# A change to a kernel

A Trainium2 kernel in raw Bass. Each change is traced through the code before it is run; then its result is given, and at the end why.

## The inputs

From the reference program:

~~~python
kernel_name = 'mk_audio_tower_d1_tok_audfeat512_r4_2a58a2'
~~~

The reference program's inputs, by name, type and shape:

~~~text
x: float32 [128, 750, 32]
L0_tok_W: float32 [512, 128]
L0_tok_b: float32 [128]
L0_attn_Wq: float32 [8, 128, 64]
L0_attn_Wk: float32 [8, 128, 64]
L0_attn_Wv: float32 [8, 128, 128]
L0_attn_Wlt: float32 [1024, 128]
L0_ffn_Wr: float32 [128, 8]
L0_ffn_br: float32 [8]
L0_ffn_W1: float32 [8, 128, 512]
L0_ffn_b1: float32 [8, 512]
L0_ffn_W2: float32 [8, 512, 128]
L0_ffn_b2: float32 [8, 128]
~~~

## The kernel

This version passes the check below. Parts that the changes do not touch are left out, as marked.

~~~python
from contextlib import ExitStack
import concourse.bass as bass
from concourse import mybir
ALU = mybir.AluOpType
ACT = mybir.ActivationFunctionType
F32 = mybir.dt.float32
F32R = mybir.dt.float32r
I32 = mybir.dt.int32
AX_X = mybir.AxisListType.X
P = 128
B, L, FEAT = 128, 750, 32
PATCH, STRIDE = 16, 8
S = (L - PATCH) // STRIDE + 1
D = 128
H, E = 8, 64
NE, FF = 8, 512
FC = FF // P
EPS = 1e-5
T = B * S
# ... lines 20 to 25 left out
HH = H // 2
UN = 2 * GB
WARM = 4
LAG_S, LAG_T, LAG_TK, LAG_M, LAG_V = 1, 2, 3, 4, 8
CT = 512
NCH = T // CT
RT = CT // P
NT = T // P
TURNS = 4
LAG_P = 2
HL = 6
AC = H * D // P
LW = D + NE + 1
ROWW = D + 2
TT = 512
TR = TT // P
ROOM = T + TT
TILES = 2 * T // TT + NE - 1
SPARE_ROW = NE * ROOM
SPARE = NE - 1
SORTED_ROWS = SPARE_ROW + SPARE * TT
CEIL = -(-SPARE * TR * ROWW // D)
Y_ROWS = 2 * T + (NE + SPARE) * TT
EARLY = 12
WIDE = 32
BY_TENSOR = tuple(range(3, 23, 4))
TBANKS = 4
LOWS, HIGHS = 3, 2
HT = TT // 2
STAR = 5
HALVES = 7
UNITS = T // HT
PAIRED = 2 * HALVES
FULLS = TILES - STAR - HALVES
SEGS = 2 * NE
XRING = 6
WRING = 3
W1B = 2 * FF
WB = FC * 2 * D
SETUP = 9
REST = TILES - STAR
UNROLLED = 4 * XRING
HALF_TILES = tuple(STAR + 1 + 2 * i for i in range(HALVES))
# ... lines 69 to 74 stand in the diff
        return
    eng.wait_ge(sem, value)
def back(g, k, lag):
    k -= lag
    while k < 0:
        g, k = g - 1, k + UN
    return g, k
def rows_of_tile(n):
    return HT // P if isinstance(n, int) and n in HALF_TILES else TR
def results_sent(n):
    if isinstance(n, int):
        return 16 * sum(rows_of_tile(m) for m in range(n % 2, n + 1, 2))
    return None
SHORT = 16 * HALVES * (TR - HT // P)
def prepared(g, k):
    return UN * (g - 1) + k - 3 if isinstance(g, int) and g < WARM else -1
def exists(g):
    return not isinstance(g, int) or 0 <= g < NG
def build(nc, x, tok_w, tok_b, wq, wk, wv, wlt, wr, br, w1, b1, w2, b2, out):
    ax_dram = nc.dram_tensor("ax_scratch", (T * H * D,), F32, kind="Internal").ap()
    h_dram = nc.dram_tensor("h_scratch", (D, T), F32, kind="Internal").ap()
    sorted_dram = nc.dram_tensor("sorted_scratch", (SORTED_ROWS, ROWW), F32, kind="Internal").ap()
    y_dram = nc.dram_tensor("y_scratch", (Y_ROWS, D), F32, kind="Internal").ap()
    h_turns = h_dram.rearrange("d (r t) -> d r t", r=RT)
    ax_in = ax_dram.rearrange("(b f h i) -> b f h i", f=D, h=H, i=S)
    ax_rows = ax_dram.rearrange("(t c) -> t c", c=H * D)
    x_rows = x.rearrange("b l f -> b (l f)")
    with ExitStack() as ctx, nc.allow_non_contiguous_dma("biases once"):
        def sb(name, shape, dt=F32, stack=ctx):
            return stack.enter_context(nc.sbuf_tensor(name, shape, dt))
        def sem(name):
            return ctx.enter_context(nc.semaphore(name))
        ident = sb("ident", [P, P])
        center = sb("center", [P, P])
        average = sb("average", [P, 1])
        ones = sb("ones", [P, P])
        turnw = sb("turnw", [D, LW])
        before, wrc = turnw[:, 0:P], turnw[:, D:LW]
        closing = ExitStack()
        ylt = sb("ylt", [P, EARLY - 8, RT, D], stack=closing)
        closing.close()
        listing = ExitStack()
        holds = sb("holds", [1, NE, UNITS], stack=listing)
# ... lines 118 to 132 left out
        wlt_h = sb("wlt_h", [P, AC, D], F32R)
        wlt_l = sb("wlt_l", [P, AC, D], F32R)
        wlt_f = sb("wlt_f", [P, AC - HL, D])
        last = ExitStack()
        ywide = sb("ywide", [P, WIDE, RT, D], stack=last)
        last.close()
# ... lines 139 to 143 left out
        w2raw, w2split = (t[:].rearrange("p e (c h d) -> p e c h d", c=FC, h=2) for t in (w2room, w2s))
# ... lines 145 to 152 left out
        hid_h = sb("hid_h", [P, FC, TT], F32R, stack=hidden)
        hid_l = sb("hid_l", [P, FC, TT], F32R, stack=hidden)
        hidden.close()
        arow0 = sb("arow0", [P, RT, H * D])
        raw = arow0[:].rearrange("p r n -> p (r n)")
        hch0 = sb("hch0", [D, CT])
        first = ExitStack()
        tokw = sb("tokw", [P, 2 * KC, D], stack=first)
        tokb = sb("tokb", [D, 1], stack=first)
        pair_h = sb("pair_h", [D, H, D], F32R, stack=first)
        pair_l = sb("pair_l", [D, H, D], F32R, stack=first)
        wv_h = sb("wv_h", [D, H, D], F32R, stack=first)
        wv_l = sb("wv_l", [D, H, D], F32R, stack=first)
# ... lines 166 to 180 left out
        z = sb("z", [D, GB, H, S], stack=first)
# ... lines 182 to 190 left out
        mix_h, mix_l = (mix_room[:, j * H * GT:(j + 1) * H * GT].rearrange("d (h b i) -> d h b i", h=H, b=GB)
# ... lines 192 to 195 left out
        w1last_a = w2room[:].rearrange("p e n -> p (e n)")[:, 2 * H * GT:2 * H * GT + NE // 2 * FF]
        w1last = (w1last_a, w1last_b[:])
        wv_raw = val[:].rearrange("d a b h i -> d (a b h i)")[:, 0:H * D].rearrange("d (h f) -> d h f", h=H)
# ... lines 199 to 206 left out
        arow = [arow0, sb("arow1", [P, RT, H * D], stack=second)]
# ... lines 208 to 210 left out
        aT_f = sb("aT_f", [P, AC - HL, CT], stack=second)
# ... lines 212 to 233 left out
        blank = sb("blank", [P, 2, TR, ROWW], stack=second)
        spare_rows = h1tok[:, NT - CEIL:NT].rearrange("p n d -> p (n d)")[:, 0:SPARE * TR * ROWW].rearrange(
            "p (k r w) -> p k r w", k=SPARE, r=TR)
# ... lines 237 to 252 left out
        tin = sb("tin", [P, XRING, TR, ROWW], stack=third)
        w2t = sb("w2t", [P, WRING, WB], F32R, stack=third)
        x_both = sb("x_both", [D, 2, 2, TT], F32R, stack=third)
        x_h, x_l = x_both[:, :, 0], x_both[:, :, 1]
        yT = sb("yT", [D, 2, TT], stack=third)
        ytok = sb("ytok", [P, 2, TR, D], stack=third)
        third.close()
        fourth = ExitStack()
        sb("tile_room", [P, 2 * W1B + WRING * WB + XRING * TR * ROWW + 6 * TT + 2 * TR * D], stack=fourth)
        yearly = sb("yearly", [P, 8, RT, D], stack=fourth)
        early = [room[:, s] for room, n in ((yearly, 8), (ylt, EARLY - 8)) for s in range(n)]
        low_in = early + [ywide[:, s] for s in range(NCH - EARLY)]
        high_in = [ywide[:, s] for s in range(NCH - EARLY, WIDE)]
        high_in += early[0:NCH - len(high_in)]
        fourth.close()
        bank = [ctx.enter_context(nc.psum_tensor(f"bank{i}", [P, 512], F32))[:] for i in (0, 1)]
        pair_ps = ctx.enter_context(nc.psum_tensor("pair_ps", [P, 1024], F32))
        bank += [pair_ps[:, 0:512], pair_ps[:, 512:1024]]
        bank += [ctx.enter_context(nc.psum_tensor(f"bank{i}", [P, 512], F32))[:] for i in (4, 5, 6, 7)]
        front_ps, score_ps, probT_ps, mix_ps, val_ps = bank[0:2], bank[2:4], bank[4:6], bank[6], bank[7]
        opening_x, opening_z = ((front_ps[1], bank[2]), (bank[4], bank[5])), (front_ps[1], bank[2], bank[3], bank[4])
        turn_ps, proj_ps, count_ps = (bank[0], bank[1], bank[4], bank[7]), bank[6], bank[5]
        hl_ps = pair_ps[:].rearrange("p (a n) -> p a n", a=2)[:, :, 0:2 * LW].rearrange("p a (b w) -> p a b w", b=2)
        tok_ps = [hl_ps[:, r // 2, r % 2, 0:D] for r in range(RT)]
        xt_ps, hid_ps, y_ps, yt_ps = bank[0], (bank[1], bank[4], bank[7], bank[2]), (bank[6], bank[5]), bank[3]
        sum_ps = hid_ps
        ws_small, ws_tok, ws_qk, ws_v, ws_lt, ws_1 = (sem(n) for n in (
            "ws_small", "ws_tok", "ws_qk", "ws_v", "ws_lt", "ws_1"))
        ws_2 = [sem(f"ws_2_{e}") for e in range(NE)]
        cs = sem("cs")
        qkT_done, qkT_kept, pair_done, pair_kept = (sem(n) for n in ("qkT_done", "qkT_kept", "pair_done", "pair_kept"))
        split_v, split_lt, high_kept, low_kept, split_c = (sem(n) for n in (
            "split_v", "split_lt", "high_kept", "low_kept", "split_c"))
        ws_b1, ws_last, w1_based, ws_b2 = (sem(n) for n in ("ws_b1", "ws_last", "w1_based", "ws_b2"))
        x_in = [sem("x_in0"), sem("x_in1")]
        hp_kept = sem("hp_kept")
        xT_done, xT_kept, h_done, h_kept, h_out = (sem(n) for n in ("xT_done", "xT_kept", "h_done", "h_kept", "h_out"))
        htok_done, sixes_kept, moments_kept, var_kept, xcent_kept, rstd_kept, xtok_kept = (sem(n) for n in (
            "htok_done", "sixes_kept", "moments_kept", "var_kept", "xcent_kept", "rstd_kept", "xtok_kept"))
        xnT_kept, xnh_kept, xnl_kept, xn_done, xtokh_kept, xtokl_kept = (sem(n) for n in (
            "xnT_kept", "xnh_kept", "xnl_kept", "xn_done", "xtokh_kept", "xtokl_kept"))
        z_done, z_kept = sem("z_done"), sem("z_kept")
        score_done, peak_kept, cent_kept, exp_kept, total_kept, inv_kept = (sem(n) for n in (
            "score_done", "peak_kept", "cent_kept", "exp_kept", "total_kept", "inv_kept"))
        prob_kept, probT_done, probTh_kept, probTl_kept = (sem(n) for n in (
            "prob_kept", "probT_done", "probTh_kept", "probTl_kept"))
        mix_done, mixh_kept, mixl_kept, val_done, val_kept = (sem(n) for n in (
            "mix_done", "mixh_kept", "mixl_kept", "val_done", "val_kept"))
        val_out = [sem("val_out0"), sem("val_out1")]
        a_in = [sem("a_in0"), sem("a_in1")]
        h_in = [sem("h_in0"), sem("h_in1")]
        aT_done, aTh_kept, aTl_kept, proj_done, h1_kept = (sem(n) for n in (
            "aT_done", "aTh_kept", "aTl_kept", "proj_done", "h1_kept"))
        wrc_done, wrc_kept, lean_kept, square_kept, var2_kept, rstd2_kept, shift_kept = (sem(n) for n in (
            "wrc_done", "wrc_kept", "lean_kept", "square_kept", "var2_kept", "rstd2_kept", "shift_kept"))
        route, mask_kept, gap_kept, gapexp_kept, count_done, posi_kept = (sem(n) for n in (
            "route", "mask_kept", "gap_kept", "gapexp_kept", "count_done", "posi_kept"))
        trow_kept, res_done, res_kept, goal_kept = (sem(n) for n in (
            "trow_kept", "res_done", "res_kept", "goal_kept"))
        scattered = [sem("scattered0"), sem("scattered1")]
        passed, padi_kept, table_set, ready_kept = (sem(n) for n in (
            "passed", "padi_kept", "table_set", "ready_kept"))
        table, pads_in, spares_in = (sem(n) for n in ("table", "pads_in", "spares_in"))
        tile_in = [sem(f"tile_in{i}") for i in range(XRING)]
        w1_in = [sem("w1_in0"), sem("w1_in1")]
        w2_in = [sem(f"w2_in{i}") for i in range(WRING)]
        xt_done, xh_kept, xl_kept = (sem(n) for n in ("xt_done", "xh_kept", "xl_kept"))
        hid_done, hidh_kept, hidl_kept, part_done = (sem(n) for n in ("hid_done", "hidh_kept", "hidl_kept", "part_done"))
        yT_kept, yt_done, ytok_kept = (sem(n) for n in ("yT_kept", "yt_done", "ytok_kept"))
        y_out = [sem("y_out0"), sem("y_out1")]
        low_landed = [sem(f"low_landed{i}") for i in range(-(-NCH // LOWS))]
        high_landed = [sem(f"high_landed{i}") for i in range(-(-NCH // HIGHS))]
        dve_low, dve_sum, pe_low, pe_sum, pe_sum_kept, real_kept, out_sent = (sem(n) for n in (
            "dve_low", "dve_sum", "pe_low", "pe_sum", "pe_sum_kept", "real_kept", "out_sent"))
        Z_FIRST = {6: 9, 7: 11}
        Z_MID = {2: 5, 3: 7, 5: 8}
        Z_THEN = {1: 4, 2: 6, 6: 10}
        NR = 25
        block = ctx.enter_context(nc.Block())
        mm = nc.tensor.matmul
        def three(dst, wh, wl, vh, vl, start, stop):
            mm(dst, wh, vh, start=start, stop=False)
            mm(dst, wh, vl, start=False, stop=False)
            return mm(dst, wl, vh, start=False, stop=stop)
        def steps_first(eng, step):
            for g in range(WARM):
                for k in range(UN):
                    step(g, k, g // 2, g % 2)
            with eng.Fori(WARM // 2, NG // 2 - 1) as i:
                for q in (0, 1):
                    for k in range(UN):
                        step(2 * i + q, k, i, q)
            for g in (NG - 2, NG - 1):
                for k in range(UN):
                    step(g, k, NG // 2 - 1, g % 2)
            for k in range(LAG_V):
                step(NG, k, NG // 2, 0)
        def steps_second(eng, chunk):
# ... lines 351 to 354 left out
            with eng.Fori(NE // 2, (NCH - 3) // 2) as i:
                chunk(2 * i + 1, i, 1, True)
                chunk(2 * i + 2, i + 1, 0, True)
            chunk(NCH - 2, (NCH - 3) // 2, 1, True)
            chunk(NCH - 1, (NCH - 1) // 2, 0, False)
        def tiles(eng, step):
            for n in range(UNROLLED):
                step(n, n // XRING, n % XRING)
            with eng.Fori(UNROLLED // XRING, (TILES - 2) // XRING) as i:
                for q in range(XRING):
                    step(XRING * i + q, i, q)
            for n in range((TILES - 2) // XRING * XRING, TILES + 1):
                step(n, n // XRING, n % XRING)
        def landed_with(c, together):
            return 16 * min(together, NCH - c // together * together)
        def is_tile(n):
            return not isinstance(n, int) or 0 <= n < TILES
        def pool_waits(*waits):
            for sm, v in waits:
                at_least(nc.gpsimd, sm, v)
            nc.gpsimd.sem_inc(passed, 1)
        def lay_pads(eng, experts):
            eng.wait_ge(padi_kept, 1)
            for e in experts:
                row = eng.value_load(padi[0:1, e:e + 1], min_val=e * ROOM, max_val=e * ROOM + T)
                eng.dma_start(sorted_dram[bass.ds(row, TT), :].rearrange("(p r) w -> p r w", p=P),
                              blank[:, e // (NE // 2)]).then_inc(pads_in, 16)
        def first_part_computed(eng):
            eng.wait_ge(h_out, 16 * NG)
            eng.wait_ge(val_kept, H * NG)
        def first_part_over(eng):
            eng.wait_ge(h_out, 16 * NG)
            for half in (0, 1):
                eng.wait_ge(val_out[half], 16 * NG)
        @block.sync
        def _(sp):
            def load_x(g, i, q):
                at_least(sp, xT_done, KC * (g - 1))
                if isinstance(g, int):
                    src = x_rows[g * GB:(g + 1) * GB, 0:NROW * ROW]
                else:
                    src = x_rows[bass.ds(g * GB, GB), 0:NROW * ROW]
                sp.dma_start(xin[:, q], src.rearrange("b (r c) -> r b c", c=ROW)).then_inc(x_in[q], 16)
            def store_h(g):
                at_least(sp, hp_kept, g + 1)
                n = GT // RT
                dst = h_turns[:, :, g * n:(g + 1) * n] if isinstance(g, int) else h_turns[:, :, bass.ds(g * n, n)]
                sp.dma_start(dst, hP[:]).then_inc(h_out, 16)
            def load_a(c, i, q):
                at_least(sp, aT_done, AC * (c - 1))
                if isinstance(c, int):
                    rows, cols = ax_rows[c * CT:(c + 1) * CT, :], h_turns[:, :, c * P:(c + 1) * P]
                else:
                    rows, cols = ax_rows[bass.ds(c * CT, CT), :], h_turns[:, :, bass.ds(c * P, P)]
                sp.dma_start(arow[q][:], rows.rearrange("(p r) n -> p r n", p=P)).then_inc(a_in[q], 16)
                at_least(sp, h1_kept, c - 1)
                sp.dma_start(hch[q][:].rearrange("d (r p) -> d r p", r=RT), cols).then_inc(h_in[q], 16)
            load_x(0, 0, 0)
            sp.dma_start(tokw[:], tok_w.rearrange("(c p) d -> p c d", p=P)).then_inc(ws_tok, 16)
            sp.wait_ge(x_in[0], 16)
            load_x(1, 0, 1)
            sp.dma_start(wv_raw, wv.rearrange("h d f -> d h f")).then_inc(ws_v, 16)
            store_h(0)
            def step(g, k, i, q):
                nxt = g + 1
                if k == 0 and exists(g + 2):
                    load_x(g + 2, i + 1, q)
                if k == 3 and exists(nxt):
                    store_h(nxt)
                if isinstance(g, int) and g == NG - 1 and k == 0:
                    sp.wait_ge(low_kept, NE)
                    for half in (0, 1):
                        sp.wait_ge(val_out[half], 16 * (CT // GT + 1))
                    load_a(0, 0, 0)
                gv, h = back(g, k, LAG_V)
                if h % HH == HH - 1 and exists(gv):
                    half = h // HH
                    at_least(sp, val_kept, H * gv + h + 1)
                    dst = ax_in[gv * GB:(gv + 1) * GB] if isinstance(gv, int) else ax_in[bass.ds(gv * GB, GB)]
                    sp.dma_start(dst[:, :, half * HH:(half + 1) * HH, :].rearrange("b f h i -> f b (h i)"),
                                 val[:, half].rearrange("f b h i -> f b (h i)")).then_inc(val_out[half], 16)
            steps_first(sp, step)
            first_part_computed(sp)
            load_a(1, 0, 1)
            first_part_over(sp)
            def chunk(c, i, q, more):
                if not isinstance(c, int) or c + 2 < NCH:
                    load_a(c + 2, i + 1, q)
                if isinstance(c, int) and c < NE:
                    sp.dma_start(w2raw[:, c, :, 1], w2[c].rearrange("(c p) d -> p c d", p=P)).then_inc(ws_2[c], 16)
            steps_second(sp, chunk)
            def expert(n):
                return sp.value_load(whosei[0:1, n:n + 1] if isinstance(n, int) else whosei[0:1, bass.ds(n, 1)],
                                     min_val=0, max_val=NE - 1)
            def weights(ap, e, width):
                return ap[:, e * width:(e + 1) * width] if isinstance(e, int) else ap[:, bass.ds(e * width, width)]
            def load_w1(n, q):
                e = expert(n)
                at_least(sp, hid_done, FC * (n - 1))
                sp.dma_start(w1t[:, q % 2].bitcast(F32), weights(w1s[:].rearrange("d e n -> d (e n)"), e, W1B).bitcast(F32)
                             ).then_inc(w1_in[q % 2], 16)
            def load_w2(n, q):
                e = expert(n)
                at_least(sp, part_done, FC * (n - WRING + 1))
                sp.dma_start(w2t[:, q % WRING].bitcast(F32), weights(w2s[:].rearrange("p e n -> p (e n)"), e, WB).bitcast(F32)
                             ).then_inc(w2_in[q % WRING], 16)
            def load_tile(n, i, q):
# ... lines 462 to 464 left out
                if isinstance(n, int):
                    at_least(sp, y_out[q % 2], results_sent(n - XRING))
                else:
                    sp.wait_ge(y_out[q % 2], 16 * TR * (XRING // 2 * (i - 1) + q // 2 + 1) - SHORT * (1 - q % 2))
# ... lines 469 to 472 left out
            sp.wait_ge(aT_done, AC * (NCH - 1))
            for half in (0, 1):
                sp.wait_ge(scattered[half], 16 * 2 * RT * ((NCH - 3) // 2))
# ... lines 476 to 480 left out
            sp.wait_ge(proj_done, AC * NCH)
            for n in range(3):
                load_w2(n, n)
            full = [16 * 2 * RT * ((NCH + 1 - half) // 2) for half in (0, 1)]
            def tile(n, i, q):
# ... lines 486 to 491 left out
                elif isinstance(n, int) and n == 1:
                    load_w1(3, 3)
                    lay_pads(sp, range(NE))
                elif isinstance(n, int) and n + 3 == STAR:
# ... lines 496 to 499 left out
                    for half in (0, 1):
                        sp.wait_ge(scattered[half], full[half])
# ... lines 502 to 511 left out
            most = [results_sent(TILES - 1 - (TILES - 1 - half) % 2) for half in (0, 1)]
            below_last, sent = ([sp.value_load(real[0:1, k, half:half + 1], min_val=most[half] - 8 * TR * (REST - PAIRED),
# ... lines 514 to 518 left out
            for half in (0, 1):
                sp.wait_ge(y_out[half], below_last[half])
            for c in range(NCH):
# ... lines 522 to 527 left out
            for half in (0, 1):
                sp.wait_ge(y_out[half], sent[half])
            for c in range(NCH):
                b = c - (WIDE - (NCH - EARLY))
                if b >= 0 and b in BY_TENSOR:
                    sp.wait_ge(pe_low, BY_TENSOR.index(b) + 1)
                elif b >= 0:
                    sp.wait_ge(dve_low, BY_DVE.index(b) + 1)
                load_y(c, high_in[c], 0, high_landed[c // HIGHS])
            for half in (0, 1):
                sp.wait_ge(y_out[half], most[half])
        @block.gpsimd
        def _(pool):
# ... lines 541 to 582 left out
            def high_xtok(g, q):
                pool_waits((xtok_kept, g + 1), (mix_done, UN * (g - 1)))
# ... lines 585 to 588 left out
            def turn_round(g):
                pool_waits((h_kept, g + 1), (h_out, 16 * g))
# ... lines 591 to 596 left out
            def step(g, k, i, q):
# ... lines 598 to 621 left out
                if j >= 0 and j % 2 == 0 and j // 2 < NE:
# ... lines 623 to 626 left out
                    at = slice(e * FF, (e + 1) * FF)
# ... lines 628 to 639 left out
                laid[0] += 1
                ins.then_inc(goal_kept, 1)
                pool.wait_ge(goal_kept, laid[0])
            lay(pool.iota(base[:], pattern=[[ROOM, NE]], base=0, channel_multiplier=0,
                          allow_small_or_imprecise_dtypes=True))
            lay(pool.iota(ebase[:], pattern=[[ROOM, NE]], base=0, channel_multiplier=0,
                          allow_small_or_imprecise_dtypes=True))
            for half in (0, 1):
                lay(pool.iota(trow[:, half, :, :, D:D + 1].bitcast(I32), pattern=[[-T, 2], [1, RT]],
                              base=T + (half - 2) * CT, channel_multiplier=RT))
            lay(pool.memset(trow[:, :, :, :, D - 1:D], 1.0))
            lay(pool.memset(blank[:], 0.0))
            lay(pool.memset(spare_rows, 0.0))
            lay(pool.iota(blank[:, :, :, D:D + 1].bitcast(I32), pattern=[[TT, 2], [1, TR]], base=2 * T,
                          channel_multiplier=TR))
            lay(pool.iota(spare_rows[:, :, :, D:D + 1].bitcast(I32), pattern=[[TT, SPARE], [1, TR]], base=2 * T + NE * TT,
                          channel_multiplier=TR))
            LAID = laid[0]
            assert LAID == SETUP
            def set_table():
                for ins in (pool.iota(thresholds[:], pattern=[[HT, UNITS]], base=0, channel_multiplier=0,
                                      allow_small_or_imprecise_dtypes=True),
                            pool.iota(full_no[:], pattern=[[1, FULLS]], base=0, channel_multiplier=0,
                                      allow_small_or_imprecise_dtypes=True),
                            pool.iota(half_no[:], pattern=[[1, HALVES]], base=0, channel_multiplier=0,
                                      allow_small_or_imprecise_dtypes=True),
                            pool.iota(to_split[:], pattern=[[-2, 3]], base=HALVES - 2, channel_multiplier=0,
                                      allow_small_or_imprecise_dtypes=True),
                            pool.iota(star_row[:], pattern=[[TT, STAR]], base=0, channel_multiplier=0,
                                      allow_small_or_imprecise_dtypes=True),
                            pool.memset(len_line[:, 0:SEGS], 0.0),
                            pool.memset(seg_start[:, SEGS:SEGS + 1], float(SPARE_ROW)),
                            pool.iota(seg_step[:].rearrange("o (a e) -> o a e", a=2), pattern=[[0, 2], [0, NE]], base=1,
                                      channel_multiplier=0, allow_small_or_imprecise_dtypes=True)):
                    ins.then_inc(table_set, 1)
                pool.wait_ge(table_set, TABLE_SET - 1)
                ins = pool.iota(seg_step[:, NE - 1:SEGS:NE], pattern=[[NE - 1, 2]], base=1 - NE, channel_multiplier=0,
                                allow_small_or_imprecise_dtypes=True)
                ins.then_inc(table_set, 1)
            def lay_spare(k):
                row = SPARE_ROW + k * TT
                pool.dma_start(sorted_dram[row:row + TT, :].rearrange("(p r) w -> p r w", p=P),
                               spare_rows[:, k]).then_inc(spares_in, 16)
# ... lines 683 to 708 stand in the diff
                    b = (q - 1) % XRING
# ... lines 710 to 715 stand in the diff
            tiles(pool, tile)
        @block.scalar
        def _(act):
            A = nc.scalar.activation
            act.dma_start(tokb[:], tok_b.rearrange("(d o) -> d o", o=1)).then_inc(ws_small, 16)
            act.dma_start(raw[:, 0:H * E], wq.rearrange("h d e -> d h e")).then_inc(ws_qk, 16)
            act.dma_start(raw[:, H * E:2 * H * E], wk.rearrange("h d e -> d h e")).then_inc(ws_qk, 16)
            act.wait_ge(cs, 9)
            def keep_xT(g, c, room=front_ps[1]):
                at_least(act, xT_done, KC * g + c + 1)
                at_least(act, h_done, g)
                A(xT[:, c], room[:, 0:GB * NROW].rearrange("p (b r) -> p b r", b=GB), ACT.Copy).then_inc(xT_kept, 1)
            def keep_h(g):
                at_least(act, h_done, g + 1)
                at_least(act, htok_done, g)
                at_least(act, hp_kept, g)
                A(hT[:], front_ps[0][:, 0:GT], ACT.Identity, bias=tokb[:]).then_inc(h_kept, 1)
            def keep_xnh(g, q):
                at_least(act, xn_done, g + 1)
                at_least(act, z_done, H * g)
                at_least(act, xnl_kept, g)
                A(xn_h[:], front_ps[0][:, 0:GT], ACT.Copy).then_inc(xnh_kept, 1)
            def keep_xnT(g, q):
                at_least(act, xn_done, g + 1)
                at_least(act, score_done, UN * (g - 1))
                A(xnT[:, q], front_ps[0][:, 0:GT], ACT.Copy).then_inc(xnT_kept, 1)
            def keep_z(g, h, room=front_ps[1]):
                at_least(act, z_done, H * g + h + 1)
                at_least(act, score_done, UN * (g - 1) + (h // HH + 1) * GB)
                A(z[:, :, h, :], room[:, 0:GT].rearrange("d (b j) -> d b j", b=GB), ACT.Copy).then_inc(z_kept, 1)
            def keep_zs(g, k, when):
                if k in when and exists(g + when[k] // H):
                    keep_z(g + when[k] // H, when[k] % H)
            A(total[:, 0], ones[0:S, 0:HH], ACT.Copy)
            for c in range(KC):
                keep_xT(0, c, opening_x[0][c])
            act.wait_ge(ws_small, 16)
            keep_h(0)
            act.dma_start(wrs[:], wr).then_inc(ws_small, 16)
            act.dma_start(brs[:], br.partition_broadcast(P)).then_inc(ws_small, 16)
            act.dma_start(raw[:, 2 * H * E:2 * H * E + AC * D], wlt.rearrange("(c p) d -> p c d", p=P)).then_inc(ws_lt, 16)
            for c in range(KC):
                keep_xT(1, c, opening_x[1][c])
# ... lines 759 to 762 left out
            def step(g, k, i, q):
# ... lines 764 to 775 left out
                if exists(gm):
# ... lines 777 to 779 left out
                    at_least(act, val_done, H * gm + HH * half - HH)
# ... lines 781 to 789 left out
                if exists(gv):
                    a = H * gv + h
# ... lines 792 to 809 left out
            def keep_aTh(c, j):
                m = AC * c + j
                at_least(act, aT_done, m + 1)
                at_least(act, proj_done, m - TURNS + 1)
                dst = aT_h[:, j % TURNS] if j < HL else aT_f[:, j - HL]
                A(dst, turn_ps[j % TURNS][:], ACT.Copy).then_inc(aTh_kept, 1)
# ... lines 816 to 820 left out
            def keep_squares(c, q, half):
                at_least(act, lean_kept, c + 1)
                at_least(act, rstd2_kept, c)
# ... lines 824 to 827 left out
            def keep_trow(c, q, half):
                at_least(act, shift_kept, c + 1)
                at_least(act, scattered[q], 16 * 2 * RT * (c // 2) if isinstance(c, int) else 8 * 2 * RT * (c - q))
# ... lines 831 to 834 left out
                ins.then_inc(trow_kept, 1)
# ... lines 836 to 844 left out
            def keep_x(n, q):
                at_least(act, xt_done, n + 1)
                at_least(act, hid_done, FC * (n - 1))
                w = P * rows_of_tile(n)
                A(x_h[:, q % 2, 0:w], xt_ps[:, 0:w], ACT.Copy).then_inc(xh_kept, 1)
            def keep_hid(n, f):
                at_least(act, hid_done, FC * n + f + 1)
                at_least(act, part_done, FC * (n - 1) + f + 1)
                w = P * rows_of_tile(n)
                A(hid_h[:, f, 0:w], hid_ps[f][:, 0:w], ACT.Relu).then_inc(hidh_kept, 1)
            for j in range(AC):
                keep_aTh(0, j)
            def chunk(c, i, q, more):
                for j in range(AC):
# ... lines 859 to 871 left out
                    if j == AC - 1:
# ... lines 873 to 882 left out
            def keep_yT(m, b, e):
                at_least(act, part_done, FC * (m + 1))
# ... lines 885 to 889 left out
            def tile(n, i, q):
                first = isinstance(n, int) and n == 0
                if is_tile(n) and not first:
# ... lines 893 to 899 left out
                if is_tile(n - 1):
                    e = act.value_load(whosei[0:1, n - 1:n] if isinstance(n, int) else whosei[0:1, bass.ds(n - 1, 1)],
                                       min_val=0, max_val=NE - 1)
                if is_tile(n) and not first:
                    keep_hid(n, 1)
                if is_tile(n - 1):
                    keep_yT(n - 1, (q - 1) % XRING, e)
                if is_tile(n) and not first:
                    keep_hid(n, 2)
                if is_tile(n + 1):
                    keep_x(n + 1, q + 1)
                if is_tile(n):
# ... lines 912 to 924 left out
            for c in range(NCH):
                send(c)
            act.wait_ge(out_sent, 16 * NCH)
        @block.vector
        def _(dve):
# ... lines 930 to 959 left out
            def keep_xnl(g):
                at_least(dve, xnT_kept, g + 1)
                at_least(dve, z_done, H * g)
# ... lines 963 to 971 left out
            def split_rest(k):
# ... lines 973 to 976 left out
                lt = raw[:, 2 * H * E:2 * H * E + AC * D].rearrange("p (c d) -> p c d", c=AC)
# ... lines 978 to 980 left out
                if k == 2:
                    dve.wait_ge(split_lt, 1)
                    V.tensor_tensor(wlt_l[:], lt, wlt_h[:].bitcast(F32), ALU.subtract).then_inc(split_lt, 1)
                    V.tensor_copy(wlt_f[:], lt[:, HL:AC]).then_inc(split_lt, 1)
# ... lines 985 to 1043 left out
            def keep_aTl(c, j):
                at_least(dve, aTh_kept, AC * c + j + 1)
                at_least(dve, proj_done, AC * c + j - TURNS + 1)
                V.tensor_tensor(aT_l[:, j % TURNS], turn_ps[j % TURNS][:], aT_h[:, j % TURNS].bitcast(F32),
                                ALU.subtract).then_inc(aTl_kept, 1)
            def keep_h1(c, i, q):
                at_least(dve, proj_done, AC * (c + 1))
# ... lines 1051 to 1056 left out
            def keep_var2(c):
                at_least(dve, square_kept, 2 * c + 2)
                at_least(dve, rstd2_kept, c)
# ... lines 1060 to 1066 left out
            def take_logits(c, q):
                step_no[0] = 0
                at_least(dve, trow_kept, 2 * c - 2)
                at_least(dve, rstd2_kept, c + 1)
# ... lines 1071 to 1103 left out
            def weigh(c, q):
                at_least(dve, gapexp_kept, c + 1)
                at_least(dve, scattered[q], 16 * 2 * RT * (c // 2) if isinstance(c, int) else 8 * 2 * RT * (c - q))
# ... lines 1107 to 1119 left out
            def rows_of(c, q):
# ... lines 1121 to 1126 left out
                V.tensor_copy(posi[:, q], posf[:]).then_inc(posi_kept, 1)
# ... lines 1128 to 1160 left out
            def low_hid(n, f):
                at_least(dve, hidh_kept, FC * n + f + 1)
                w = P * rows_of_tile(n)
                V.scalar_tensor_tensor(hid_l[:, f, 0:w], hid_ps[f][:, 0:w], 0.0, hid_h[:, f, 0:w].bitcast(F32),
                                       ALU.max, ALU.subtract).then_inc(hidl_kept, 1)
            CHOSEN = 16
            def chunk(c, i, q, more):
# ... lines 1168 to 1171 left out
                for j in range(AC):
# ... lines 1173 to 1176 left out
                    if j == 0 and after_first:
                        if isinstance(c, int) and c == NCH - 2:
# ... lines 1179 to 1187 left out
                    if isinstance(c, int) and c == NCH - 2 and j == 2:
# ... lines 1189 to 1201 left out
                    if j == AC - 1:
# ... lines 1203 to 1205 left out
                        if isinstance(c, int) and c == NCH - 2:
# ... lines 1207 to 1211 left out
            def then(ins):
                done[0] += 1
                ins.then_inc(route, 1)
                dve.wait_ge(route, NR * NCH + done[0])
            def last_rows():
                step_no[0] = CHOSEN
                weigh(NCH - 1, (NCH - 1) % 2)
                rows_of(NCH - 1, (NCH - 1) % 2)
# ... lines 1220 to 1274 left out
            def count_fillers():
# ... lines 1276 to 1279 left out
                for k in (0, 1):
                    for half in (0, 1):
                        V.tensor_scalar(real[:, k, half:half + 1], fillers[:, k, half:half + 1], -16.0 * TR,
                                        float(results_sent(TILES - 1 - (TILES - 1 - half) % 2)), ALU.mult, ALU.add
                                        ).then_inc(real_kept, 1)
            def weigh_y(m, b):
                at_least(dve, yt_done, m + 1)
                if isinstance(m, int):
                    at_least(dve, y_out[b % 2], results_sent(m - 2))
                else:
                    dve.wait_ge(y_out[b % 2], 8 * TR * (m - b % 2) - SHORT * (1 - b % 2))
# ... lines 1291 to 1293 left out
            def tile(n, i, q):
                if is_tile(n) and not (isinstance(n, int) and n == 0):
                    for f in (0, 1, 2):
                        low_hid(n, f)
                if is_tile(n + 1):
                    low_x(n + 1, q + 1)
                if is_tile(n - 1):
                    weigh_y(n - 1, (q - 1) % XRING)
                if is_tile(n):
# ... lines 1303 to 1326 left out
            dve.wait_ge(res_kept, NCH)
# ... lines 1328 to 1332 left out
        def _(pe):
            pe.wait_ge(cs, 9)
            def turn_x(g, c, i, q, room=front_ps[1], opening=False):
                if c == 0:
                    if not opening:
                        at_least(pe, z_kept, H * (g - 1))
# ... lines 1339 to 1365 left out
            def make_z(g, h, room=front_ps[1], opening=False):
                if not opening:
                    at_least(pe, z_kept, H * g + h)
# ... lines 1369 to 1375 left out
            def make_zs(g, k, when):
                if k in when and exists(g + when[k] // H):
                    make_z(g + when[k] // H, when[k] % H)
# ... lines 1379 to 1391 left out
            for j in range(2):
                for m in range(4):
                    h = 4 * j + m
                    qT = raw[0:E, 2048 + h * D:2048 + (h + 1) * D]
                    kT = raw[0:E, 2048 + (H + h) * D:2048 + (H + h + 1) * D]
# ... lines 1397 to 1407 left out
            def step(g, k, i, q):
                if exists(g):
                    n = UN * g + k
                    half, b = k // GB, k % GB
                    at_least(pe, z_kept, H * g + (half + 1) * HH)
# ... lines 1413 to 1416 left out
                    turn_xn(g + 1)
                make_zs(g, k, Z_FIRST)
                gm, km = back(g, k, LAG_M)
                if exists(gm):
                    n = UN * gm + km
                    qm = q if k >= LAG_M else 1 - q
                    at_least(pe, probTl_kept, n + 1)
                    at_least(pe, xtokl_kept, gm + 1)
                    at_least(pe, mixl_kept, n)
                    three(mix_ps[:, 0:GT], xtok_h[:, qm, km % GB], xtok_l[:, qm, km % GB],
                          probT_h[:, km % 2], probT_l[:, km % 2], True, True).then_inc(mix_done, 1)
                make_zs(g, k, Z_MID)
                if k == 0 and exists(g + 1):
                    embed(g + 1, 2)
                if k == 1 and exists(g + 1):
                    turn_first(g + 1)
                gt, kt = back(g, k, LAG_T)
                if exists(gt):
                    n = UN * gt + kt
                    at_least(pe, prob_kept, n + 1)
                    at_least(pe, probTl_kept, n - 1)
                    for m in range(HH):
                        ins = nc.tensor.transpose(probT_ps[kt % 2][0:S, m * S:(m + 1) * S], prob[:, kt % 2, m], ident[0:S, 0:S])
                    ins.then_inc(probT_done, 1)
                gv, h = back(g, k, LAG_V)
                if exists(gv):
                    if isinstance(gv, int) and gv == 0 and h == 0:
                        pe.wait_ge(split_v, 2)
                    at_least(pe, mixl_kept, UN * gv + (h // HH + 1) * GB)
                    at_least(pe, val_kept, H * gv + h)
                    three(val_ps[:, 0:GT], wv_h[:, h], wv_l[:, h], mix_h[:, h], mix_l[:, h], True, True).then_inc(val_done, 1)
                if k == 0 and exists(g + 1):
                    embed(g + 1, 3)
                make_zs(g, k, Z_THEN)
                if k == 3 and exists(g + 2):
                    turn_x(g + 2, 0, i + 1, q)
                if k == 4 and exists(g + 2):
                    turn_x(g + 2, 1, i + 1, q)
                if k in (5, 6) and exists(g + 2):
                    embed(g + 2, k - 5)
            steps_first(pe, step)
            first_part_computed(pe)
            pe.wait_ge(split_lt, 3)
            pe.wait_ge(split_c, 2)
            def turn_a(c, j, q):
                m = AC * c + j
                if j == 0:
                    if isinstance(c, int):
                        pe.wait_ge(a_in[q], 16 * (c // 2 + 1))
                    else:
                        pe.wait_ge(a_in[q], 8 * (c - q + 2))
                if j >= TURNS:
                    at_least(pe, aTl_kept, HL * c + j - TURNS + 1)
                elif j + TURNS < HL:
                    at_least(pe, aTl_kept, HL * (c - 1) + j + TURNS + 1)
                else:
                    at_least(pe, aTh_kept, m - TURNS + 1)
                for r in range(RT):
                    ins = nc.tensor.transpose(turn_ps[j % TURNS][:, r * P:(r + 1) * P], arow[q][:, r, j * P:(j + 1) * P], ident[:])
                ins.then_inc(aT_done, 1)
            def project(c, j):
                m = AC * c + j
                if j == 0:
                    at_least(pe, h1_kept, c)
                at_least(pe, aTh_kept, m + 1)
                if j >= HL:
                    mm(proj_ps[:], wlt_f[:, j - HL], aT_f[:, j - HL], start=False, stop=j == AC - 1).then_inc(proj_done, 1)
                    return
                at_least(pe, aTl_kept, HL * c + j + 1)
                three(proj_ps[:], wlt_h[:, j], wlt_l[:, j], aT_h[:, j % TURNS], aT_l[:, j % TURNS],
                      j == 0, False).then_inc(proj_done, 1)
            def turn_h(c, q):
                at_least(pe, h1_kept, c + 1)
                at_least(pe, trow_kept, 2 * c)
                at_least(pe, res_kept, c)
                for r in range(RT):
                    ins = mm(hl_ps[:, r // 2, r % 2], h1[:, q, r * P:(r + 1) * P], turnw[:], start=True, stop=True)
                ins.then_inc(res_done, 1)
            def count(c):
                at_least(pe, mask_kept, c + 1)
                mm(count_ps[:, 64:64 + (RT + 1) * NE], before_r[:], mask_line[:, RT - 1:2 * RT].rearrange("p r e -> p (r e)"),
                   start=True, stop=False)
                ins = mm(count_ps[:, 64 + NE:64 + (RT + 1) * NE], ones_r[:], upto[:].rearrange("p r e -> p (r e)"),
                         start=False, stop=True)
                ins.then_inc(count_done, 1)
            def turn_tile(n, i, q):
                at_least(pe, tile_in[q % XRING], 16 * (i + q // XRING + 1))
                at_least(pe, xl_kept, n)
                for r in range(rows_of_tile(n)):
                    ins = nc.tensor.transpose(xt_ps[:, r * P:(r + 1) * P], tin[:, q % XRING, r, 0:D], ident[:])
                ins.then_inc(xt_done, 1)
            def first_layer(n, i, q, f):
                b = q % 2
                if f == 0:
                    at_least(pe, xl_kept, n + 1)
                    at_least(pe, w1_in[b], 16 * (XRING // 2 * i + q // 2 + 1))
                at_least(pe, hidl_kept, FC * (n - 1) + f + 1)
                if isinstance(n, int) and n == 0 and f == 3:
                    pe.wait_ge(trow_kept, 2 * NCH)
# ... lines 1516 to 1519 left out
            for j in range(AC + LAG_P):
                if j < AC:
# ... lines 1522 to 1524 left out
                if j >= AC:
                    turn_a(1, j - AC, 1)
            def chunk(c, i, q, more):
                for j in range(AC + LAG_P):
                    if more and LAG_P <= j < AC:
# ... lines 1530 to 1542 left out
                    if more and j >= AC and (not isinstance(c, int) or c + 2 < NCH):
                        turn_a(c + 2, j - AC, q)
            pe.wait_ge(wrc_kept, 4)
            steps_second(pe, chunk)
            def second_layer(n, i, q, f):
# ... lines 1548 to 1551 left out
                at_least(pe, hidl_kept, FC * n + f + 1)
                if isinstance(n, int) and n == 1 and f == 0:
                    pe.wait_ge(posi_kept, NCH)
                w = P * rows_of_tile(n)
                high, low = (w2t[:, q % WRING, (2 * f + half) * D:(2 * f + half + 1) * D] for half in (0, 1))
                three(y_ps[b][:, 0:w], high, low, hid_h[:, f, 0:w], hid_l[:, f, 0:w], f == 0, f == FC - 1).then_inc(part_done, 1)
            def turn_y(m, b):
                at_least(pe, yT_kept, m + 1)
                at_least(pe, ytok_kept, m)
                if isinstance(m, int) and m == 0:
                    pe.wait_ge(res_kept, NCH)
                    pe.wait_ge(trow_kept, 2 * NCH)
# ... lines 1564 to 1566 left out
            def tile(n, i, q):
                now, past_i, past_q = is_tile(n), i if q else i - 1, (q - 1) % XRING
                if isinstance(n, int) and n == 0:
# ... lines 1570 to 1572 left out
                    count(NCH - 1)
# ... lines 1574 to 1577 left out
                if is_tile(n - 1):
# ... lines 1579 to 1581 left out
                if is_tile(n - 1):
# ... lines 1583 to 1585 left out
                if is_tile(n + 1):
                    turn_tile(n + 1, i, q + 1)
                if is_tile(n - 1):
# ... lines 1589 to 1606 left out
            pe.wait_ge(hidl_kept, FC * TILES)
# ... lines 1608 to 1630 left out
~~~

## The check

Each version is built for the chip and then run in the instruction-level simulator with its race detector on. The run must end, and the outputs must be finite and agree with the reference within bounds. A version can fail by a data race, a semaphore race, a deadlock, NaN or inf, wrong values, a read of memory that it has not written, or a refusal by the build. The simulator fills memory that was never written with NaN and refuses most reads of bytes that still belong to an earlier tile.

## Change 1, to the kernel above

~~~diff
--- before.py
+++ after.py
@@ -69,6 +69,7 @@
 READY = 9
 BY_DVE = tuple(c for c in range(NCH) if c not in BY_TENSOR)
 TABLE_SET = 9
+UNDERWAY = 2
 assert 2 * T % TT == 0 and T % CT == 0 and GT <= 512 and HH * S == GT and H * S * D == S * H * D
 def at_least(eng, sem, value):
     if isinstance(value, int) and value <= 0:
@@ -683,26 +684,37 @@
             def root2(c, q):
                 pool_waits((var2_kept, c + 1), (trow_kept, 2 * c - 2), (mask_kept, c - 1))
                 nc.gpsimd.tensor_tensor(rstdB[:, q], varB[:], power[:], ALU.pow).then_inc(rstd2_kept, 1)
+            def landed_before(c, q):
+                return 16 * 2 * RT * (c // 2) if isinstance(c, int) else 8 * 2 * RT * (c - q)
             def scatter(c, q, first, last):
-                if first == 0:
-                    pool_waits((trow_kept, 2 * c + 2), (posi_kept, c + 1))
-                for choice, r in [(k // RT, k % RT) for k in range(first, last)]:
+                for k in range(first, last):
+                    if k == 0:
+                        pool_waits((trow_kept, 2 * c + 2), (posi_kept, c + 1))
+                    if k >= UNDERWAY:
+                        pool_waits((scattered[q], landed_before(c, q) + 16 * (k - UNDERWAY + 1)))
+                    elif not isinstance(c, int) or c > 0:
+                        pool_waits((scattered[1 - q], landed_before(c + 1, 1 - q) - 16 * (UNDERWAY - 1 - k)))
+                    choice, r = k // RT, k % RT
                     pool.indirect_dma_start(
                         out=sorted_dram, out_offset=bass.IndirectOffsetOnAxis(ap=posi[:, q, choice, r:r + 1], axis=0),
                         in_=trow[:, q, choice, r], in_offset=None).then_inc(scattered[q], 16)
             def chunk(c, i, q, more):
                 after_first = not isinstance(c, int) or c > 0
                 if after_first:
-                    scatter(c - 1, 1 - q, 0, 2)
+                    scatter(c - 1, 1 - q, 0, 3)
                 root2(c, q)
                 if after_first:
-                    scatter(c - 1, 1 - q, 2, 2 * RT)
+                    scatter(c - 1, 1 - q, 3, 2 * RT)
                 if isinstance(c, int) and c < SPARE:
                     lay_spare(c)
                 if isinstance(c, int) and c == NE:
                     set_table()
             steps_second(pool, chunk)
             scatter(NCH - 1, (NCH - 1) % 2, 0, 2 * RT)
+            def sent_before(m, half):
+                if isinstance(m, int):
+                    return results_sent(m - 2) if m > 1 else 0
+                return 8 * TR * (m - half) - SHORT * (1 - half)
             def tile(n, i, q):
                 m = n - 1
                 if is_tile(m):
@@ -710,6 +722,10 @@
                     pool_waits((tile_in[b], 16 * ((m // XRING if isinstance(m, int) else i - int(q == 0)) + 1)),
                                (ytok_kept, m + 1))
                     for r in range(rows_of_tile(m)):
+                        if r >= UNDERWAY:
+                            pool_waits((y_out[b % 2], sent_before(m, b % 2) + 16 * (r - UNDERWAY + 1)))
+                        elif not isinstance(m, int) or m > 0:
+                            pool_waits((y_out[1 - b % 2], sent_before(m + 1, 1 - b % 2) - 16 * (UNDERWAY - 1 - r)))
                         pool.indirect_dma_start(
                             out=y_dram, out_offset=bass.IndirectOffsetOnAxis(ap=tin[:, b, r, D:D + 1].bitcast(I32), axis=0),
                             in_=ytok[:, b % 2, r], in_offset=None).then_inc(y_out[b % 2], 16)
~~~

### Trace

1. Hunks in the diff's order.
- Header: adds `UNDERWAY = 2`.
- `landed_before(c, q)`: new helper giving a count on `scattered[q]`.
- `scatter`: now loops over `k`. The old wait on `trow_kept` and `posi_kept` stays at `k == 0`. New Pool waits on `scattered[q]` or `scattered[1 - q]` precede each indirect DMA except k = 0 and k = 1 of chunk 0.
- `chunk`: splits the scatters 0..3 and 3..8 around `root2`, instead of 0..2 and 2..8.
- `sent_before(m, half)`: new helper giving a count on `y_out[half]`.
- `tile`: each result row, except rows 0 and 1 of m = 0, waits on `y_out[b % 2]` or `y_out[1 - b % 2]` first.
- No buffer, bank or operand changes. `passed` receives more increments.

2. Constants. S = 92, T = 11776, NCH = 23, RT = TR = 4, TILES = 2*11776/512 + 7 = 53. One chunk makes 8 scatters, which is 128 on its parity's semaphore. `HALF_TILES` is 6, 8, ..., 18. SHORT = 16*7*2 = 224.

3. Does `landed_before` count correctly? Integer c gives 128*(c//2), the total of the earlier chunks of c's parity. For c = 4 that is chunks 0 and 2, 256. In the loop, c = 2i with q = 0 gives 64*2i = 128i, and c = 2i+1 with q = 1 gives 64*2i = 128i. Both match `8 * 2 * RT * (c - q)` in `keep_trow`. The count is right.

4. Cross-parity waits. Scatter c = 0 skips them. For c = 1, k = 0 waits on `scattered[0]` for `landed_before(2, 0) - 16` = 112, and k = 1 waits for 128. Chunk 0 has issued 128, so both can be met. In the loop, `scatter(2i, 0)` looks at `landed_before(2i+1, 1)` = 128i, and chunks 1, 3, ..., 2i-1 issued exactly 128i. `scatter(2i+1, 1)` looks at 64*(2i+2), which chunks 0..2i issued. For c = 22, k = 1 waits for 128*(23//2) = 1408 on `scattered[1]`, which is 11 odd chunks. No threshold exceeds what has been issued.

5. Could the new waits block Pool ahead of `root2`? The third scatter (k = 2) waits for base+16 with k = 0 and 1 already issued, base+32. It depends only on DMA progress. `rstd2_kept` for chunk c comes later in time, but nothing those DMAs need comes from it. `posi_kept` and `trow_kept` for c-1 were already required before `root2`. There is no cycle.

6. Tile waits. m = 0: rows 2 and 3 wait on `y_out[0]` for 16 and 32. m = 1: rows 0 and 1 wait on `y_out[0]` for 64-16 = 48 and 64. m = 6 is a half tile, so only rows 0 and 1 run, waiting on `y_out[1]` for results_sent(5) = 192 less 16, then 192. m = 7: `results_sent(6)` = 64*3+32 = 224 less 16, then 224. The first symbolic trip is n = 24, m = 23, b = 5. `sent_before(24, 0)` = 32*24-224 = 544. Even tiles 0..22 give 12*64-224 = 544. Rows 2 and 3 use `sent_before(23, 1)` = 32*22 = 704, eleven full odd tiles. For the last tile m = 52, `sent_before(53, 1)` = results_sent(51) = 26*64 = 1664, all issued. The values are reachable.

7. Do removed or moved waits expose memory? None is removed. `posi[:, q]` and `trow[:, q]` are still read after `(trow_kept, 2 * c + 2), (posi_kept, c + 1)` at k = 0, and every later k follows in program order. Reuse of `trow` and `ytok` still rests on whole-chunk and whole-tile counts. No data race arises.

8. Which increments can meet each new wait? Take chunk 0 in order. k = 0 issues `.then_inc(scattered[0], 16)`, and so does k = 1 with no wait between them. Then k = 2 runs `pool_waits((scattered[0], 0 + 16))`. Two DMAs are in flight on one semaphore and the threshold is half their sum. Is the first one's completion the only thing that can reach 16? The Trainium skill's DMA page says that DMAs on one queue are not ordered in completion. It also says that when two in flight share a semaphore, a wait for the earlier one's count can pass on the later one's partial increments, for example 8 from each. SWDGE posts +1 from all 16 engines. So 16 may come from DMA 0, from DMA 1, or from a mixture.

9. Does a later line narrow this? k = 3 waits for 32 with 0, 1 and 2 issued, again any two of three. For k = 7, the wait is base+96 with seven issued, base+112. At the next chunk, k = 0 waits for 112 with 128 issued. Only k = 1's wait for the full 128 is unambiguous. Program order on Pool orders issue, not completion, so no line closes the question.

10. Did the earlier form contain such waits? The printed waits on `scattered` in `keep_trow`, `weigh` and `sp` stand at whole-chunk totals. `weigh_y` holds tile m until all of `results_sent(m - 2)` is there, so a wait at a tile boundary cannot be met by a later tile's increments. `ws_2[c]` gives each expert's load its own semaphore, and `low_landed` and `high_landed` are waited at group totals. The printed waits thus sit where every issued increment must have arrived. The new ones stand in the middle of a group.

11. The tile part repeats the pattern. For m = 0, rows 0 and 1 each add 16 to `y_out[0]`, and row 2 waits for 16.

12. Does it matter that these waits only pace issue? No memory access relies on the exact DMA that finished, so values would stay right. The ambiguity of the wait itself remains.

13. Extra `passed` increments: no printed line waits on `passed`, and lines left out could hold such a wait. Nothing printed makes them harmful.

14. Weighing. Counts, reachability, operands and buffer reuse all hold, so deadlock, wrong values and a data race are unlikely. The first fault met would be in chunk 0's scatter at k = 2: `scattered[0]` ≥ 16 with two unordered increments of 16 outstanding, present on every schedule. The forecast is a semaphore race. The remaining doubt is whether the detector treats DMAs of the one Pool queue as completing in order.

Verdict before the run: it fails with a semaphore race (chance of passing: 24 in 100).

### Result

The version failed with a semaphore race.

~~~text
SemaphoreRace: Pool (I-2859) waits for semaphore $194 scattered0 >= 16, which can be met by Pool (I-2854) (incremented it to 16) and also by Pool (I-2857) (incremented it to 32): on hardware the wait may pass after either.
~~~

## Trying a fix

Step 8 found it: I-2859 is chunk 0's wait at `k == 2` for `scattered0` >= 16; I-2854 and I-2857 are scatters 0 and 1, raising it to 16 and 32. Step 11's `y_out` waits share the slip; each wait must count everything issued on its semaphore.

~~~diff
--- before.py
+++ after.py
@@ -691,8 +691,8 @@
                     if k == 0:
                         pool_waits((trow_kept, 2 * c + 2), (posi_kept, c + 1))
-                    if k >= UNDERWAY:
-                        pool_waits((scattered[q], landed_before(c, q) + 16 * (k - UNDERWAY + 1)))
-                    elif not isinstance(c, int) or c > 0:
-                        pool_waits((scattered[1 - q], landed_before(c + 1, 1 - q) - 16 * (UNDERWAY - 1 - k)))
+                    if k > 0 and k % UNDERWAY == 0:
+                        pool_waits((scattered[q], landed_before(c, q) + 16 * k))
+                    elif k == 0 and (not isinstance(c, int) or c > 0):
+                        pool_waits((scattered[1 - q], landed_before(c + 1, 1 - q)))
                     choice, r = k // RT, k % RT
                     pool.indirect_dma_start(
@@ -723,8 +723,8 @@
                                (ytok_kept, m + 1))
                     for r in range(rows_of_tile(m)):
-                        if r >= UNDERWAY:
-                            pool_waits((y_out[b % 2], sent_before(m, b % 2) + 16 * (r - UNDERWAY + 1)))
-                        elif not isinstance(m, int) or m > 0:
-                            pool_waits((y_out[1 - b % 2], sent_before(m + 1, 1 - b % 2) - 16 * (UNDERWAY - 1 - r)))
+                        if r > 0 and r % UNDERWAY == 0:
+                            pool_waits((y_out[b % 2], sent_before(m, b % 2) + 16 * r))
+                        elif r == 0 and (not isinstance(m, int) or m > 0):
+                            pool_waits((y_out[1 - b % 2], sent_before(m + 1, 1 - b % 2)))
                         pool.indirect_dma_start(
                             out=y_dram, out_offset=bass.IndirectOffsetOnAxis(ap=tin[:, b, r, D:D + 1].bitcast(I32), axis=0),
~~~

Pool now waits before every second DMA, for the full total issued on that semaphore: 32, 64 and 96 above a chunk's base, 32 above a tile's, and whole totals at boundaries. Later increments follow the wait in Pool's order, and at most two DMAs of the kind stay underway. The counts are already issued, so no deadlock is expected. The doubt lies in left-out lines and in faults that the first message hid. Chance of passing: 88 in 100.

The patched version passed the check.

The run confirms the pairwise waits; it was not run on a chip. The patch cures the fault but gives up the sliding window: both DMAs of a pair must land before the next is issued. "before every second DMA" is too wide: `k == 0` of chunk 0 and `r == 0` of tile 0 have no such wait. "each wait must count everything issued on its semaphore" is too strict: an increment that a wait leaves out is safe when it is ordered after the wait or after the increments that the wait counted. The `y_out` hunk was not tested alone, and the failing run never reached its fault.

## Why change 1 failed

A wait for a count must not leave out an increment that could stand in for a counted one and is ordered neither after the wait nor after the increments that it counts. Here the wait for 16 counts scatter 0 and leaves out scatter 1, which is issued before the wait and is not ordered after scatter 0's completion. The Trainium skill's page on DMA bandwidth and descriptors supplies the hardware reason: DMAs in flight complete in no fixed order, each adds sixteen single increments, and only the full sum identifies what has landed. Before the change, Pool had no wait inside a chunk or tile on these semaphores.

On a chip the faulty wait would only let Pool issue a DMA a little early. Reuse of `trow` and `ytok` is guarded by the whole-group waits in `keep_trow`, `weigh` and `weigh_y`, so the printed code shows no harm (not run).

The trace in hindsight. The forecast of the trace was right, and step 8 decided it. One sentence of step 10 is too broad: that the printed waits sit where every issued increment must have arrived. At g == NG - 1, `sp.wait_ge(val_out[half], 16 * (CT // GT + 1))` asks for far less than `sp` itself has issued on `val_out` by then. Step 10's remark on `weigh_y` gives the better test, whether a later increment can be issued before the wait's own total is there. The forecast does not rest on that sentence. Step 10's last sentence is too broad as well: the new waits at `k == 1` and `r == 1` stand at whole totals of the other parity, as step 9 says for `k == 1`. The closing doubt, whether the detector takes DMAs of one Pool queue as completing in order, is settled for this wait on their shared semaphore: it does not. The second place, step 11's wait on `y_out[0]` for 16, has the same form but was not reached. The patched version raises both to the totals issued. Step 13 rested on left-out lines for `passed`; the message does not bear on it.

To carry over. When a change throttles DMAs by waiting on their own completion semaphore, compare each threshold with the sum of all increments already issued on it. A threshold below that sum names no particular DMA, even when the DMAs share one queue, unless the later DMAs were held back until the threshold was reached.
